# A change to a kernel

A Trainium2 kernel in raw Bass. Each change is traced through the code before it is run; then its result is given, and at the end why.

## The inputs

From the reference program:

~~~python
kernel_name = 'mk_macaron_d2_jaxref_r8_d14b69'
~~~

The reference program's inputs, by name, type and shape:

~~~text
L0_attn_x: float32 [32, 256, 128]
L0_attn_ln_g: float32 [128]
L0_attn_ln_b: float32 [128]
L0_attn_W_h: float32 [128, 512]
L0_attn_b_h: float32 [512]
L0_attn_W_qk: float32 [128, 128]
L0_attn_b_qk: float32 [128]
L0_attn_os_gamma: float32 [4, 128]
L0_attn_os_beta: float32 [4, 128]
L0_attn_rel_emb: float32 [32, 1]
L0_attn_W_out: float32 [256, 128]
L0_attn_b_out: float32 [128]
L0_ffn_w1: float32 [512, 128]
L0_ffn_b1: float32 [512]
L0_ffn_w2: float32 [128, 512]
L0_ffn_b2: float32 [128]
L1_attn_Wq: float32 [128, 1024]
L1_attn_Wk: float32 [128, 1024]
L1_attn_Wv: float32 [128, 1024]
L1_attn_Wg: float32 [128, 1024]
L1_attn_bg: float32 [1024]
L1_attn_Wo: float32 [1024, 128]
L1_ffn_router_w: float32 [128, 8]
L1_ffn_router_b: float32 [8]
L1_ffn_w_c_fc: float32 [8, 128, 512]
L1_ffn_b_c_fc: float32 [8, 1, 512]
L1_ffn_w_gate: float32 [8, 128, 512]
L1_ffn_b_gate: float32 [8, 1, 512]
L1_ffn_w_c_proj: float32 [8, 512, 128]
L1_ffn_b_c_proj: float32 [8, 1, 128]
~~~

## The kernel

This version passes the check below. Parts that the changes do not touch are left out, as marked.

~~~python
from contextlib import ExitStack
import numpy as np
import concourse.bass as bass
from concourse import mybir
F32 = mybir.dt.float32
BF16 = mybir.dt.bfloat16
U32 = mybir.dt.uint32
F32R = mybir.dt.float32r
ALU = mybir.AluOpType
ACT = mybir.ActivationFunctionType
AX = mybir.AxisListType
P = 128
BATCHES, SEQ, DIM = 32, 256, 128
TILES = SEQ // P
# ... lines 15 to 17 left out
FFN_HID = 512
FC = FFN_HID // P
GROUP = 32
HID = 256
EC = HID // P
BUCKETS = 32
HEADS, DIM_HEAD = 16, 64
INNER = HEADS * DIM_HEAD
PAIRS = INNER // P
EXPERTS, TOP_K = 8, 2
CAP = int(1.2 * TOP_K * SEQ // EXPERTS)
MOE_HID = 512
MC = MOE_HID // P
# ... lines 31 to 34 left out
NEWTON = 3
PIECES = 1 + NEWTON
AHEAD = 56
AHEAD_ATTENTION = 44
X_PART = 16
KNOWN = 2
LANDED = 4
class Signal:
    def __init__(self, core, name, per=1, credit=0):
        self.sem = core.sem(name)
        self.per, self.credit = per, credit * per
    def at(self, b, lag=0, j=None):
        j = self.per - 1 if j is None else j
        return b * self.per + (lag * self.per + j + 1 + self.credit)
class Core:
    def __init__(self, nc, ctx):
        self.nc, self.ctx, self.stage = nc, ctx, "all"
        self.whole = ctx
        self.taken, self.spent = [], []
    def sb(self, name, shape, dt=F32):
        return self.ctx.enter_context(self.nc.sbuf_tensor(f"{self.stage}_{name}", shape, dt))
    def banks(self, n=8):
        return [self.ctx.enter_context(self.nc.psum_tensor(f"{self.stage}_bank{i}", [P, 512], F32))
# ... lines 58 to 72 left out
def setup_stage(k, d):
    nc = k.nc
    with ExitStack() as ctx:
        outer, k.ctx, k.stage = k.ctx, ctx, "setup"
        w1 = k.sb("w1", [P, FC, DIM])
        w2 = k.sb("w2", [P, 1, FFN_HID])
# ... lines 79 to 85 stand in the diff
        xv = d["x"].rearrange("b (t p) d -> p (b t) d", p=P)
        w_in = k.sem("ffn_w_in")
        k.b_in = k.dma_sem("ffn_b_in")
        prepared = k.sem("prepared")
        signs = k.sem("signs")
        chain = Chain(k, "vector_chain")
        bin_ready = k.sem("bin_ready")
        wt_ps = k.sem("wT_in_psum")
        wt_done = k.sem("weights_ready")
        with nc.Block() as block:
            @block.sync
            def _(sp):
                sp.dma_start(k.ident[:, :], d["ident"]).then_inc(w_in, 16)
                sp.dma_start(w1[:, :, :], d["w1"].rearrange("(c p) d -> p c d", p=P)).then_inc(w_in, 16)
                sp.dma_start(w2[:, 0, :], d["w2"]).then_inc(w_in, 16)
# ... lines 101 to 103 left out
            def _(pool):
                nc.gpsimd.memset(k.zeros[:, :], 0.0).then_inc(prepared, 1)
                nc.gpsimd.iota(k.slot_ids[:, :], [[1, EXPERTS * CAP]], base=1, channel_multiplier=0,
                               allow_small_or_imprecise_dtypes=True).then_inc(prepared, 1)
                nc.gpsimd.iota(k.batch_row[:, :, :].rearrange("p (b t) h -> p b (t h)", t=TILES), [[CAP, BATCHES], [0, TILES * TOP_K]], base=-1,
                               channel_multiplier=0, allow_small_or_imprecise_dtypes=True).then_inc(prepared, 1)
            @block.scalar
            def _(act):
                act.wait_ge(w_in, 48)
# ... lines 113 to 124 stand in the diff
                    pe.wait_ge(bin_ready, i + 1)
                    for c in range(FC):
                        last = nc.tensor.transpose(bank[i][:, c * P:(c + 1) * P], bin_w[:, i, c * P:(c + 1) * P], k.ident[:, :])
                    last.then_inc(wt_ps, 1)
            @block.vector
            def _(dve):
                def link(ins):
                    chain.link(dve, ins)
                nc.vector.memset(k.x[:, BATCHES * TILES:, :], 0.0).then_inc(prepared, 1)
                nc.vector.memset(k.stats[:, BATCHES * TILES:, :], 0.0).then_inc(prepared, 1)
                dve.wait_ge(w_in, 48)
                link(nc.vector.tensor_reduce(absum[:, 0:FC], w1[:, :, :], AX.X, ALU.add, apply_absolute_value=True))
                link(nc.vector.tensor_reduce(absum[:, FC:FC + 1], w2[:, :, :], AX.X, ALU.add, apply_absolute_value=True))
# ... lines 138 to 153 stand in the diff
        self.sem, self.n = k.sem(name), 0
    def link(self, dve, ins):
        self.n += 1
        ins.then_inc(self.sem, 1)
        dve.wait_ge(self.sem, self.n)
class Norm:
    def __init__(self, k, i):
        self.k, self.roots = k, 1
        self.mean = k.sb(f"mean{i}", [P, X_TILES])
        self.var = k.sb(f"var{i}", [P, 2, X_TILES])
        self.tmp = k.sb(f"norm_tmp{i}", [P, 2, X_TILES])
        self.r = k.sb(f"rstd{i}", [P, 2, X_TILES])
        self.rstd, self.rstd2 = self.r[:, 0, :], self.r[:, 1, :]
    def moments(self, dve, chain, lo, hi):
        nc, st, c = self.k.nc, self.k.stats, slice(lo, hi)
        mean, d, v = self.mean[:, c], self.tmp[:, 0, c], self.var[:, 0, c]
# ... lines 170 to 180 left out
    def newton(self, dve, chain, lo, hi):
# ... lines 182 to 184 left out
        chain.link(dve, nc.vector.tensor_tensor(tmp, tmp, v, ALU.mult))
        chain.link(dve, nc.vector.scalar_tensor_tensor(r, tmp, 1.5, r, ALU.add, ALU.mult))
    def columns(self, dve, chain, lo, hi):
        self.moments(dve, chain, lo, hi)
        for _ in range(NEWTON):
            self.newton(dve, chain, lo, hi)
    def piece(self, dve, chain, lo, hi, n):
        if n == 0:
# ... lines 193 to 225 stand in the diff
    nc.gpsimd.tensor_tensor(k.wv1[:, :, 0:DIM_HEAD], k.wv[:, :].rearrange("p (h d) -> p h d", d=DIM_HEAD),
                            last_row[:, :].rearrange("p (h d) -> p h d", d=DIM_HEAD), ALU.subtract).then_inc(done, 1)
    nc.gpsimd.tensor_copy(k.wv1[:, :, DIM_HEAD:], k.ident[:, None, P - 1:P].broadcast_to([P, HEADS, 1])).then_inc(done, 1)
    pool.wait_ge(done, 2)
class RouteAhead:
    TKE = TOP_K * EXPERTS
    def __init__(self, k, batches, norm, steps, tiles, experts, ps, rows, room=None):
        self.k, self.nc, self.batches, self.norm, self.rows = k, k.nc, batches, norm, rows
        self.first, self.every, self.lags = steps
        self.tiles, self.experts = tiles, experts
        self.xT_bank, self.logits_bank, self.counts_bank, self.sent = ps
        if room is None:
            self.xn = k.sb("route_xn", [P, TILES, DIM])[:, :, :]
            self.xT = k.sb("route_xT", [P, TILES, DIM])[:, :, :]
        else:
            self.xn, self.xT = room
        self.hots = 1 if room is not None else 2
        self.parts = k.sb("route_parts", [P, 2, 2, TILES, DIM], F32R)
        self.hot = k.sb("route_hot", [P, self.hots, TILES, EXPERTS * CAP], F32R)
        self.logits = k.sb("route_logits", [P, TILES, EXPERTS])
        self.top = k.sb("route_top", [P, TILES, 8])
        self.top_at = k.sb("route_top_at", [P, TILES, 8], U32)
        self.top_atf = k.sb("route_top_atf", [P, TILES, TOP_K])
        self.mask = k.sb("route_mask", [P, TILES, TOP_K, EXPERTS], BF16)
        self.masked = k.sb("route_masked", [P, TILES, TOP_K, EXPERTS])
        self.pos = k.sb("route_pos", [P, TILES, TOP_K])
        self.base = k.sb("route_row_base", [P, TILES, TOP_K])
        self.over = k.sb("route_over", [P, TILES, TOP_K])
        self.slot = k.sb("route_slot", [P, TILES, TOP_K])
        self.xn_ready = k.sem("route_xn_ready")
        self.step = k.sem("route_split_step")
        self.split_done = k.sem("route_parts_ready")
        self.xT_ps = k.sem("route_xT_in_psum")
        self.xT_sb = k.sem("route_xT_ready")
        self.logits_ps = k.sem("route_logits_in_psum")
        self.logits_sb = k.sem("route_logits_read")
        self.counts_sb = k.sem("route_counts_read")
        self.chain = Chain(k, "route_chain")
        self.chosen = k.sem("route_chosen")
        self.mask_sb = k.sem("route_mask_ready")
        self.count_ps = k.sem("route_count_in_psum")
        self.routed = k.sem("route_slots_ready")
        self.hot_first = k.sem("route_first_choice_hot")
        self.hot_sb = k.sem("route_hot_ready")
        self.sent_ps = k.sem("route_sent_in_psum")
        self.sent_sb = k.sem("route_rows_ready")
    def at(self, what, turn):
        n = turn - self.first - self.lags[what]
        return n // self.every if n >= 0 and n % self.every == 0 and n // self.every < self.batches else None
    def last_turn(self):
        return self.first + self.every * (self.batches - 1) + max(self.lags.values())
    def on_gpsimd(self, pool, turn):
# ... lines 278 to 280 left out
        if n is not None:
# ... lines 282 to 285 left out
            nc.gpsimd.tensor_copy(high, self.xn).then_inc(self.step, 1)
            pool.wait_ge(self.step, n + 1)
            nc.gpsimd.tensor_tensor(low, self.xn, high, ALU.subtract).then_inc(self.split_done, 1)
# ... lines 289 to 297 left out
    def on_tensor(self, pe, turn):
# ... lines 299 to 327 left out
        for h, (lo, hi) in enumerate(self.experts):
# ... lines 329 to 341 left out
    def on_scalar(self, act, turn):
        nc = self.nc
        for g, tiles in enumerate(self.tiles):
            n = self.at(f"copy{g}", turn)
            if n is not None:
                act.wait_ge(self.xT_ps, len(self.tiles) * n + g + 1)
                if n:
                    act.wait_ge(self.logits_ps, n)
                nc.scalar.copy(self.xT[:, tiles[0]:tiles[-1] + 1, :],
                               self.xT_bank[:, 0:len(tiles) * P].rearrange("p (t n) -> p t n", t=len(tiles))).then_inc(self.xT_sb, 1)
        for h, (lo, hi) in enumerate(self.experts):
            n = self.at(f"land{h}", turn)
            if n is not None:
                act.wait_ge(self.sent_ps, len(self.experts) * n + h + 1)
                nc.scalar.copy(self.rows[:, lo:hi, n * CAP:(n + 1) * CAP],
                               self.sent[:, 0:(hi - lo) * CAP].rearrange("p (e s) -> p e s", e=hi - lo)).then_inc(self.sent_sb, 1)
    def banks_read(self, pe, turn):
        for what, done, per, g in [("copy0", self.xT_sb, 1, 0), ("choose", self.logits_sb, 1, 0), ("assign", self.counts_sb, 1, 0),
                                   ("land0", self.sent_sb, 2, 0), ("land1", self.sent_sb, 2, 1)]:
# ... lines 361 to 363 left out
    def read_psum(self, dve, turn):
        nc, k = self.nc, self.k
        n = self.at("choose", turn)
        if n is not None:
            dve.wait_ge(self.logits_ps, n + 1)
            nc.vector.tensor_tensor(self.logits[:, :, :], self.logits_bank.rearrange("p (t e) -> p t e", t=TILES),
                                    k.b_router[:, None, :].broadcast_to([P, TILES, EXPERTS]), ALU.add).then_inc(self.logits_sb, 1)
        n = self.at("assign", turn)
        if n is not None:
            dve.wait_ge(self.count_ps, n + 1)
            nc.vector.tensor_tensor(self.masked[:, :, :, :].rearrange("p t k e -> p (t k e)"), self.counts_bank,
                                    self.mask[:, :, :, :].rearrange("p t k e -> p (t k e)"), ALU.mult).then_inc(self.counts_sb, 1)
    def on_vector(self, dve, turn):
        nc, k = self.nc, self.k
        def link(ins):
            self.chain.link(dve, ins)
# ... lines 380 to 397 left out
        if n is not None:
# ... lines 399 to 403 left out
            nc.vector.tensor_tensor(self.mask[:, :, :, :].rearrange("p t k e -> p (t k) e"),
                                    k.iota_experts[:, None, :].broadcast_to([P, TILES * TOP_K, EXPERTS]),
                                    self.top_atf[:, :, :].rearrange("p t k -> p (t k)")[:, :, None].broadcast_to([P, TILES * TOP_K, EXPERTS]),
                                    ALU.is_equal).then_inc(self.mask_sb, 1)
# ... lines 408 to 410 left out
        if n is not None:
# ... lines 412 to 419 left out
            nc.vector.scalar_tensor_tensor(k.take_at[:, n * TILES:(n + 1) * TILES, :], p, float(CAP), self.base[:, :, :], ALU.min, ALU.add)
            nc.vector.scalar_tensor_tensor(self.slot[:, :, :], p, float(CAP), o, ALU.min, ALU.add).then_inc(self.routed, 1)
        for t in range(TILES):
            n = self.at(f"hot{t}", turn)
            if n is not None:
                dve.wait_ge(self.hot_first, TILES * n + t + 1)
                dve.wait_ge(self.routed, n + 1)
                hot = self.hot[:, n % self.hots, t, :]
# ... lines 428 to 433 stand in the diff
def ffn_stage(k, name, d, first=False, route=0):
    nc = k.nc
    with ExitStack() as ctx:
        outer, k.ctx, k.stage = k.ctx, ctx, name
        norm, ahead = k.norms
        ahead.roots = 2 if first else 1
# ... lines 440 to 452 stand in the diff
        xT_sb = Signal(k, "x_parts_ready")
# ... lines 454 to 461 stand in the diff
        wv1_done = k.sem("wv_less_last_row_ready") if first else None
        last_row = k.sb("wv_last_row", [P, INNER]) if first else None
        def rows(p):
            return k.x[:, p * DT:(p + 1) * DT, :]
        with nc.Block() as block:
            @block.sync
            def _(sp):
                for spent in k.spent:
                    sp.sem_clear(spent)
                if first:
                    sp.dma_start(k.pos_bias[:, :], d["off_block"]).then_inc(k.rest_in, 16)
                    sp.dma_start(k.rel[:, :], d["rel"].rearrange("n o -> o n").broadcast_to([P, BUCKETS])).then_inc(k.rest_in, 16)
                    for dst, src in k.resident:
                        sp.dma_start(dst, src).then_inc(k.rest_in, 16)
                    sp.dma_start(last_row[:, :], k.wv_last_row).then_inc(k.last_row_in, 16)
# ... lines 477 to 520 stand in the diff
                def own_norm(b):
                    if first:
                        if b < 4 or 8 <= b < 12:
                            part = b // 8
                            if b % 8 == 0:
                                dve.wait_ge(k.x_in[KNOWN + part], 16)
                            for t in range(2 * TILES):
                                i = X_PART * (KNOWN + part) + 2 * TILES * (b % 8) + t
                                last = nc.vector.bn_stats(k.stats[:, i, :], k.x[:, i, :])
                            if b % 8 == 3:
                                last.then_inc(late, 1)
                                dve.wait_ge(late, 2 + part)
                        elif b < 16:
                            part, piece = b // 8, b % 8 - 4
                            lo = X_PART * (KNOWN + part)
                            norm.piece(dve, chain, lo, X_TILES if part else lo + X_PART, piece)
# ... lines 537 to 550 stand in the diff
                    if route:
                        routing.read_psum(dve, b)
                        routing.on_vector(dve, b)
                for p in range(2):
                    normalise(p)
                    low_part(p)
                normalise(2)
# ... lines 558 to 573 stand in the diff
                    nc.vector.tensor_copy(k.tri[:, :], k.tri_in[:, :]).then_inc(late, 1)
                    nc.vector.memset(k.ones[:, :], 1.0).then_inc(late, 1)
                    nc.vector.tensor_scalar(k.bg_half[:, :], k.bg[:, :], 0.5, None, ALU.mult).then_inc(late, 1)
                    dve.wait_ge(late, 6)
# ... lines 578 to 619 stand in the diff
                    act.wait_ge(k.b_in, 32)
                def high_part(p):
                    act.wait_ge(xT_ps.sem, xT_ps.at(p))
                    if p >= 2:
                        act.wait_ge(h_ps.sem, h_ps.at(p - 2))
                    nc.scalar.copy(parts[:, p % 2, 0, :], bank[ROWS_T][:, :]).then_inc(high_sb.sem, 1)
                def gelu(p):
                    if p >= 2:
# ... lines 628 to 646 stand in the diff
        k.norms.reverse()
        k.leave(outer)
def gau_stage(k, name):
    nc = k.nc
    with ExitStack() as ctx:
        outer, k.ctx, k.stage = k.ctx, ctx, name
        norm, ahead = k.norms
        ahead.roots = 1
        chain = Chain(k, "norm_chain")
# ... lines 656 to 673 left out
        bank = k.banks()
        QK, V, GATE, KV, T, OUT, SIM, LQ = range(8)
        scales = k.sem("residual_scales")
        z_ready = Signal(k, "z_ready")
        spread = Signal(k, "residual_spread", per=TILES)
# ... lines 679 to 701 left out
        summed = Signal(k, "x_updated", credit=1)
        stat = Signal(k, "stats_done")
        with nc.Block() as block:
            @block.sync
            def _(sp):
# ... lines 707 to 709 left out
                sp.dma_start(flat, k.zeros[:, None, :].broadcast_to([P, ROWS * DIM // P // 512, 512])).then_inc(k.zeroed, 16)
# ... lines 711 to 806 left out
            def _(act):
# ... lines 808 to 816 left out
                def quadratic_key(b, lag):
                    act.wait_ge(qk_sb.sem, qk_sb.at(b, lag))
                    act.wait_ge(sim_ps.sem, sim_ps.at(b, lag - 1))
                    nc.scalar.activation(quad_kT[:, :], qkT[:, :], ACT.Identity, bias=k.os_beta[:, 2:3],
                                         scale=k.os_gamma[:, 2:3]).then_inc(qk_head.sem, 1)
# ... lines 822 to 829 left out
                def silu_gate(b, lag, par, first=False):
# ... lines 831 to 833 left out
                    for c in range(EC):
                        last = nc.scalar.activation(gateT[:, par, c, :], bank[GATE][:, c * SEQ:(c + 1) * SEQ], ACT.Silu,
                                                    bias=k.b_gate[:, c:c + 1])
# ... lines 837 to 888 left out
            def _(dve):
# ... lines 890 to 899 left out
                def normalise(b, lag):
                    dve.wait_ge(z_ps.sem, z_ps.at(b, lag - 1))
                    for t in range(TILES):
                        last = norm.apply(z[:, t, :], b, lag, t, norm.rstd2)
                    last.then_inc(z_ready.sem, 1)
# ... lines 905 to 978 left out
def lin_stage(k, name, route):
    nc = k.nc
    UNITS, HU, OUTS, HALVES = 4, 512, 2 * TILES * 2, 2
    DH1 = DIM_HEAD + 1
    SCALE = float(DIM_HEAD) ** -0.5
    with ExitStack() as ctx:
        outer, k.ctx, k.stage = k.ctx, ctx, name
        norm, ahead = k.norms
        ahead.roots = 1
        chain = Chain(k, "norm_chain")
        xn = k.sb("xn", [P, TILES, DIM])
# ... lines 990 to 1002 left out
        bank = k.banks()
        room = (k.landed[:, 0, :, 0, :], k.landed[:, 1, 0, :, :])
        routing = RouteAhead(k, route, ahead, LINEAR_AHEAD, [(0, 1)], [(0, 4), (4, 8)],
# ... lines 1006 to 1008 left out
        late = k.sem("late_rows_added")
# ... lines 1010 to 1023 left out
        o_ps = Signal(k, "heads_in_psum", per=OUTS, credit=1)
        o_sb = Signal(k, "heads_ready", per=OUTS, credit=1)
# ... lines 1026 to 1028 left out
        summed = Signal(k, "x_updated", credit=1)
        stat = Signal(k, "stats_done")
        with nc.Block() as block:
# ... lines 1032 to 1177 left out
            def _(act):
# ... lines 1179 to 1205 left out
                def gates(b, lag, j):
# ... lines 1207 to 1209 left out
                    for i in range(2):
                        c = 2 * j + i
                        last = nc.scalar.activation(tanh[:, c, :], bank[(j + 2) % UNITS][:, i * SEQ:(i + 1) * SEQ], ACT.Tanh,
                                                    bias=k.bg_half[:, c:c + 1], scale=0.5)
# ... lines 1214 to 1291 left out
            def _(dve):
                for s in (o_sb, oT_sb, summed):
                    dve.sem_inc(s.sem, s.credit)
                def normalise(b, lag):
                    dve.wait_ge(xT_ps.sem, xT_ps.at(b, lag - 1))
                    if not (isinstance(b, int) and b + lag == 0):
                        dve.wait_ge(xn1_ready.sem, xn1_ready.at(b, lag - 1))
                    for t in range(TILES):
                        last = norm.apply(xn[:, t, :], b, lag, t)
                    last.then_inc(xn_ready.sem, 1)
# ... lines 1302 to 1331 left out
                def update(b):
# ... lines 1333 to 1335 left out
                    dve.wait_ge(summed.sem, summed.at(b))
                    for t in range(TILES):
                        last = stats_of(k, b, t)
                    last.then_inc(stat.sem, 1)
# ... lines 1340 to 1379 left out
                dve.wait_ge(stat.sem, stat.at(route - 1))
                ahead.columns(dve, chain, 0, TILES * route)
                for b in range(LINEAR_FROM, BATCHES - 1):
                    if b == AHEAD // TILES:
                        dve.wait_ge(stat.sem, stat.at(AHEAD // TILES - 1))
# ... lines 1385 to 1393 left out
                dve.wait_ge(stat.sem, stat.at(BATCHES - 1))
        k.norms.reverse()
        k.leave(outer)
class Plan:
    def __init__(self, chunks, route_step, combine_in):
# ... lines 1399 to 1405 stand in the diff
                                "assign": 3, "first": 3, "hot0": 4, "hot1": 4, "send0": 4, "land0": 5, "send1": 5, "land1": 6}
ROUTE_LAGS = {"norm": 0, "transpose": 1, "router": 2, "mask": 3, "count": 4, "assign": 5, "hot0": 8, "hot1": 9,
              "send0": 10, "send1": 11}
SENDS = "send0", "send1"
GATHER_LEAD = 5
EXPERT_ROWS = BATCHES * CAP
# ... lines 1412 to 1414 left out
class Chunk:
    def __init__(self, sizes, n):
        self.n = n
        first = sum(sizes[:n])
        self.batches = list(range(first, first + sizes[n]))
        self.first, self.width = first * CAP, sizes[n] * CAP
        self.whole = self.width // P
        self.left = self.width - self.whole * P
        self.blocks = self.whole + (self.left > 0)
        self.stores = (self.whole > 0) + (self.left > 0)
class Carried:
    def __init__(self, k, batches, not_gathered, last_kept, gather_rows, add_rows):
        self.k, self.batches, self.not_gathered = k, batches, not_gathered
        self.last_kept, self.gather_rows, self.add_rows = last_kept, gather_rows, add_rows
    def gather(self, pool):
        for kept, at in self.last_kept:
# ... lines 1431 to 1433 left out
    def combine(self, dve, b, late):
        n = 3 * (b - self.batches[0])
        def link(ins):
            ins.then_inc(late, 1)
            dve.wait_ge(late, n + 1)
        self.add_rows(b, link, late)
        dve.wait_ge(late, n + 2)
        for t in range(TILES):
            last = stats_of(self.k, b, t)
        last.then_inc(late, 1)
        dve.wait_ge(late, n + 3)
def moe_stage(k, name, how, out=None):
# ... lines 1446 to 1448 left out
    plan = [Chunk(sizes, n) for n in range(len(sizes))]
    UNITS = len(plan) * EXPERTS
    WIDE = max(c.width for c in plan)
    BLOCKS = max(c.blocks for c in plan)
    XN, PARTS = 3, 3
    TKE = TOP_K * EXPERTS
    FC, GATE, SENT, OUT, ROUTE = 0, 2, 4, 5, 6
    LOGITS, COUNTS = SEQ, SEQ + 64
    with ExitStack() as ctx:
        outer, k.ctx, k.stage = k.ctx, ctx, name
        norm, ahead = k.norms
        ahead.roots = 1
        norm_chain = Chain(k, "norm_chain")
        xn = k.sb("xn", [P, XN, TILES, DIM])
# ... lines 1463 to 1469 left out
        mask = k.sb("mask", [P, 2, TILES, TOP_K, EXPERTS], BF16)
        masked = k.sb("masked", [P, 2, TILES, TOP_K, EXPERTS])
        gap = k.sb("gap", [P, 2, TILES, 1])
        th = k.sb("tanh_gap", [P, 2, TILES, 1])
        pos = k.sb("pos", [P, 2, TILES, TOP_K])
        base = k.sb("row_base", [P, 2, TILES, TOP_K])
# ... lines 1476 to 1483 stand in the diff
        act_in = k.sb("act", [P, 2, MC, BLOCKS * P])
        expert_out = k.sb("expert_out", [P, 2, BLOCKS, DIM])
        bank = k.banks()
        xn_ready = k.sem("xn_ready")
        step = k.sem("split_step")
# ... lines 1489 to 1492 left out
        chain = k.sem("route_chain")
# ... lines 1494 to 1513 left out
        stored = k.dma_sem("stored") if out is not None else None
# ... lines 1515 to 1520 left out
        def slots_of(c):
# ... lines 1522 to 1528 left out
            if c.n:
                first, gap_of = how.combine_in[c.n]
# ... lines 1531 to 1557 left out
        with nc.Block() as block:
            @block.sync
            def _(sp):
                for spent in k.spent:
                    sp.sem_clear(spent)
                dst = k.rows_out.rearrange("(e s) d -> e s d", e=EXPERTS)
# ... lines 1564 to 1573 left out
                def store(c):
                    lo, hi = c.batches[0], c.batches[-1] + 1
# ... lines 1576 to 1587 left out
            def _(pool):
                steps = [0]
                def link(ins):
                    steps[0] += 1
                    ins.then_inc(step, 1)
                    pool.wait_ge(step, steps[0])
                def split(b):
# ... lines 1595 to 1636 left out
            def _(pe):
# ... lines 1638 to 1644 left out
                def router(b):
# ... lines 1646 to 1651 left out
                def count(b):
# ... lines 1653 to 1673 left out
                def up(i, j):
                    c, e = unit(i)
                    n = i * MC + j
                    if j == 0 and e % 4 == 0:
                        pe.wait_ge(sent_sb, 2 * c.batches[-1] + 1 + e // 4)
                    if n >= 2:
                        pe.wait_ge(fc_sb, n - 1)
                    nc.tensor.matmul(bank[FC + j % 2][:, 0:c.width], k.w_fc[:, e, j * P:(j + 1) * P],
                                     rows[c.n][:, e, 0:c.width], start=True, stop=True).then_inc(fc_ps, 1)
                    if n >= 2:
                        pe.wait_ge(prod_sb, n - 1)
                    nc.tensor.matmul(bank[GATE + j % 2][:, 0:c.width], k.w_gate[:, e, j * P:(j + 1) * P],
                                     rows[c.n][:, e, 0:c.width], start=True, stop=True).then_inc(gate_ps, 1)
# ... lines 1687 to 1718 left out
            def _(act):
# ... lines 1720 to 1737 left out
                def bias_fc(i, j):
# ... lines 1739 to 1743 left out
                    nc.scalar.activation(fc[:, j, 0:c.width], bank[FC + j % 2][:, 0:c.width], ACT.Identity,
                                         bias=k.b_fc[:, e * MC + j:e * MC + j + 1]).then_inc(fc_sb, 1)
# ... lines 1746 to 1768 left out
            def _(dve):
                links = [0]
                def link(ins):
                    links[0] += 1
                    ins.then_inc(chain, 1)
                    dve.wait_ge(chain, links[0])
                def normalise(b):
                    if b >= XN:
                        dve.wait_ge(split_done, b - XN + 1)
                        dve.wait_ge(xT_ps, b - XN + 1)
                    for t in range(TILES):
                        last = norm.apply(xn[:, b % XN, t, :], b, 0, t)
                    last.then_inc(xn_ready, 1)
                def choose(b):
# ... lines 1783 to 1809 left out
                def assign(b):
# ... lines 1811 to 1901 left out
def program(nc, d):
    with ExitStack() as ctx:
        k = Core(nc, ctx)
        k.x = k.sb("x", [P, X_TILES, DIM])
        k.stats = k.sb("stats", [P, X_TILES, 6])
        k.norms = [Norm(k, i) for i in range(2)]
        k.ident = k.sb("ident", [P, P])
# ... lines 1909 to 1915 left out
        k.rest_in = k.dma_sem("rest_in")
# ... lines 1917 to 1934 left out
        k.rows_out = nc.dram_tensor("rows_out", (ROWS, DIM), F32, kind="Internal").ap()
        k.slot_ids = k.sb("slot_ids", [P, EXPERTS * CAP])
        k.zeroed = k.dma_sem("zeroed")
# ... lines 1938 to 1944 left out
        k.carried = None
        k.gap_ahead = k.sb("gap_ahead", [P, FIRST_PLAN.chunks[0] * TILES])
        last_needed, k.resident = k.resident, []
        with ExitStack() as early:
# ... lines 1949 to 1959 stand in the diff
            k.zeros = k.sb("zeros", [P, 512])
            k.buckets = k.sb("buckets", [P, GROUP])
            k.tri_in = k.sb("tri_in", [P, P])
            k.ln_g = load("ln_g", [P, 1])
# ... lines 1964 to 1973 left out
            k.resident += last_needed + [(k.buckets[:, :], d["bucket_onehot"]), (k.tri_in[:, :], d["tri"])]
            k.rest_n = 16 * (len(k.resident) + 2)
            setup_stage(k, d)
            ffn_stage(k, "ffn0", d, first=True)
# ... lines 1978 to 1984 stand in the diff
            k.ctx = pair
            k.rows_ahead = k.sb("rows_ahead", [P, EXPERTS, LAST_PLAN.chunks[0] * CAP])
            lin_stage(k, "lin4", LAST_PLAN.chunks[0])
            moe_stage(k, "moe5", LAST_PLAN, d["out"])
def device_inputs(v):
    def rows(a):
        return np.ascontiguousarray(np.broadcast_to(a[None, :], (P, a.shape[0])))
    def columns(a):
        return np.ascontiguousarray(a.reshape(-1, P).T)
    def chunks(a):
# ... lines 1995 to 2030 left out
~~~

## The check

Each version is built for the chip and then run in the instruction-level simulator with its race detector on. The run must end, and the outputs must be finite and agree with the reference within bounds. A version can fail by a data race, a semaphore race, a deadlock, NaN or inf, wrong values, a read of memory that it has not written, or a refusal by the build. The simulator fills memory that was never written with NaN and refuses most reads of bytes that still belong to an earlier tile. The race detector takes semaphore waits and drains, with what follows from them, as order. Queue order serves between TensorE's matmuls and transposes, except in the row-tile case below; on another engine it does not order a compute instruction's write after an earlier compute instruction's read, whatever the distance. It also counts as data races, when nothing orders them, two engines on one PSUM bank and 32-partition quadrant, reads included; two matmuls from different row tiles of one tiling mode into one bank and quadrant; and two Pool instructions in which different Q7 cores both read or both write the same 16 partitions, the cores being counted from each operand's start partition. A wait on an engine's compute instruction covers its earlier compute instructions. Most reads of SBUF or PSUM bytes last written under another tensor's name are refused, padding included.

## Change 1, to the kernel above

~~~diff
--- before.py
+++ after.py
@@ -79,7 +79,6 @@
         absum = k.sb("absum", [P, FC + 1])
         alpha = k.alpha
         sgn = k.sb("sign", [P, 2, 512])
-        dif = k.sb("dif", [P, 2, 512])
         bin_w = k.sb("bin_w", [P, 2, 512])
         bank = k.banks(2)
         k.x_in = [k.dma_sem(f"x_in{i}") for i in range(4)]
@@ -113,12 +112,13 @@
                 nc.scalar.activation(sgn[:, 0, :], w1[:, :, :].rearrange("p c d -> p (c d)"), ACT.Sign).then_inc(signs, 1)
                 nc.scalar.activation(sgn[:, 1, :], w2[:, 0, :], ACT.Sign).then_inc(signs, 1)
                 act.dma_start(k.b1[:, :], d["b1"]).then_inc(k.b_in, 16)
-                act.dma_start(k.b2[:, :], d["b2"]).then_inc(k.b_in, 16)
+                act.dma_start(k.b2[:, :], d["b2"][0:1, :].rearrange("o d -> d o")).then_inc(k.b_in, 16)
                 for i in range(KNOWN, 4):
                     act.dma_start(k.x[:, X_PART * i:X_PART * (i + 1), :], xv[:, X_PART * i:X_PART * (i + 1), :]).then_inc(k.x_in[i], 16)
                 for i, wt in enumerate((k.w1T, k.w2T)):
                     act.wait_ge(wt_ps, i + 1)
                     nc.scalar.copy(wt[:, :, :].rearrange("p c d -> p (c d)"), bank[i][:, :]).then_inc(wt_done, 1)
+                nc.scalar.copy(k.w2_whole[:, :, :].rearrange("p c d -> p (c d)"), bank[1][:, SPLIT * P:]).then_inc(wt_done, 1)
             @block.tensor
             def _(pe):
                 for i in range(2):
@@ -138,16 +138,16 @@
                 link(nc.vector.tensor_scalar(alpha[:, 0:FC], absum[:, 0:FC], 1.0 / DIM, None, ALU.mult))
                 link(nc.vector.tensor_scalar(alpha[:, FC:], absum[:, FC:], 1.0 / FFN_HID, None, ALU.mult))
                 dve.wait_ge(signs, 2)
-                link(nc.vector.scalar_tensor_tensor(dif[:, 1, :], sgn[:, 1, :], alpha[:, FC:], w2[:, 0, :], ALU.mult, ALU.subtract))
-                nc.vector.tensor_copy(bin_w[:, 0, :], sgn[:, 0, :]).then_inc(bin_ready, 1)
-                nc.vector.tensor_tensor(bin_w[:, 1, :], w2[:, 0, :], dif[:, 1, :], ALU.add).then_inc(bin_ready, 1)
+                for i in range(2):
+                    nc.vector.tensor_copy(bin_w[:, i, :], sgn[:, i, :]).then_inc(bin_ready, 1)
+                nc.vector.tensor_scalar(k.out_scale[:, :], alpha[:, FC:], 0.5, None, ALU.mult).then_inc(prepared, 1)
                 for i in range(KNOWN):
                     dve.wait_ge(k.x_in[i], 16)
                     for t in range(X_PART * i, X_PART * (i + 1)):
                         last = nc.vector.bn_stats(k.stats[:, t, :], k.x[:, t, :])
                 link(last)
                 k.norms[0].columns(dve, chain, 0, X_PART * KNOWN)
-                dve.wait_ge(prepared, 5)
+                dve.wait_ge(prepared, 6)
         k.leave(outer)
 class Chain:
     def __init__(self, k, name):
@@ -193,33 +193,38 @@
             self.moments(dve, chain, lo, hi)
         else:
             self.newton(dve, chain, lo, hi)
-    def apply(self, dst, b, lag, t, rstd=None):
+    def apply(self, dst, b, lag, t, rstd=None, engine=None):
         i = b * TILES + (lag * TILES + t)
         r = self.rstd if rstd is None else rstd
         nc = self.k.nc
-        return nc.vector.tensor_scalar(dst, self.k.x[:, i, :], self.mean[:, i:i + 1] if isinstance(i, int) else self.mean[:, bass.ds(i, 1)],
+        return (engine or nc.vector).tensor_scalar(dst, self.k.x[:, i, :], self.mean[:, i:i + 1] if isinstance(i, int) else self.mean[:, bass.ds(i, 1)],
                                        r[:, i:i + 1] if isinstance(i, int) else r[:, bass.ds(i, 1)], ALU.subtract, ALU.mult)
 def x_of(k, b, lag=0, n=TILES):
     i = b * TILES + lag * TILES
     return k.x[:, i:i + n, :] if isinstance(i, int) else k.x[:, bass.ds(i, n), :]
 def stats_of(k, b, t):
     return k.nc.vector.bn_stats(k.stats[:, b * TILES + t, :], k.x[:, b * TILES + t, :])
-def group_bias(k, pool, step):
-    nc = k.nc
-    n = 0
-    pool.wait_ge(k.rest_in, k.rest_n)
-    nc.gpsimd.memset(k.bias_sum[:, :], 0.0).then_inc(step, 1)
-    for i in range(BUCKETS):
-        nc.gpsimd.tensor_scalar(k.bias_one[:, i % 2, :], k.buckets[:, :], float(i), k.rel[:, i:i + 1], ALU.is_equal, ALU.mult).then_inc(step, 1)
-        n += 2
-        pool.wait_ge(step, n)
-        nc.gpsimd.tensor_tensor(k.bias_sum[:, :], k.bias_sum[:, :], k.bias_one[:, i % 2, :], ALU.add).then_inc(step, 1)
-    n += 1
-    pool.wait_ge(step, n)
-    for q in range(P // GROUP):
-        s = slice(q * GROUP, (q + 1) * GROUP)
-        nc.gpsimd.tensor_scalar(k.pos_bias[s, s], k.bias_sum[s, :], float(DIM) ** 0.5, None, ALU.mult).then_inc(step, 1)
-    pool.wait_ge(step, n + P // GROUP)
+class GroupBias:
+    def __init__(self, k, step):
+        self.k, self.step, self.n = k, step, 0
+    def add(self, pool, lo, hi):
+        k, nc = self.k, self.k.nc
+        if lo == 0:
+            pool.wait_ge(k.rest_in, k.rest_n)
+            nc.gpsimd.memset(k.bias_sum[:, :], 0.0).then_inc(self.step, 1)
+        for i in range(lo, hi):
+            nc.gpsimd.tensor_scalar(k.bias_one[:, i % 2, :], k.buckets[:, :], float(i), k.rel[:, i:i + 1], ALU.is_equal, ALU.mult).then_inc(self.step, 1)
+            self.n += 2
+            pool.wait_ge(self.step, self.n)
+            nc.gpsimd.tensor_tensor(k.bias_sum[:, :], k.bias_sum[:, :], k.bias_one[:, i % 2, :], ALU.add).then_inc(self.step, 1)
+    def spread(self, pool):
+        k, nc = self.k, self.k.nc
+        self.n += 1
+        pool.wait_ge(self.step, self.n)
+        for q in range(P // GROUP):
+            s = slice(q * GROUP, (q + 1) * GROUP)
+            nc.gpsimd.tensor_scalar(k.pos_bias[s, s], k.bias_sum[s, :], float(DIM) ** 0.5, None, ALU.mult).then_inc(self.step, 1)
+        pool.wait_ge(self.step, self.n + P // GROUP)
 def weights_less_last_row(k, pool, last_row, done):
     nc = k.nc
     pool.wait_ge(k.last_row_in, 16)
@@ -428,6 +433,8 @@
                 nc.vector.scalar_tensor_tensor(hot, k.slot_ids[:, :], self.slot[:, t, 1:2], hot,
                                                ALU.is_equal, ALU.add).then_inc(self.hot_sb, 1)
 DUO = 2
+SPLIT = 3
+ON_SCALAR = 1
 TURNS = BATCHES // DUO
 DT = DUO * TILES
 DS = DUO * SEQ
@@ -440,13 +447,17 @@
         chain = Chain(k, "norm_chain")
         xn = k.sb("xn", [P, DT, DIM])
         parts = k.sb("x_parts", [P, 2, 2, DS], F32R)
-        hT = k.sb("hT", [P, 2, FC, DS])
+        hT = k.sb("hT", [P, SPLIT, DS])
+        h_whole = k.sb("h_whole", [P, 2, FC - SPLIT, DS])
+        h_high_of = k.sb("h_high", [P, 2, SPLIT, DS], F32R)
+        h_low_of = k.sb("h_low", [P, SPLIT, DS], F32R)
+        outT = k.zeros if route else k.sb("outT", [P, DS])
         bank = k.banks(8 if route else 6)
         ROWS_T, OUT = 4, 5
         routing = RouteAhead(k, route, ahead, TURNS_AHEAD, [(0, 1)], [(0, 4), (4, 8)],
                              (bank[6][:, 0:SEQ], bank[6][:, SEQ:SEQ + TILES * EXPERTS],
                               bank[6][:, SEQ + 64:SEQ + 64 + TILES * TOP_K * EXPERTS], bank[7]),
-                             k.rowsT[:, 0, :, :]) if route else None
+                             k.rowsT[:, :, :]) if route else None
         xn_ready = Signal(k, "xn_ready")
         xT_ps = Signal(k, "xT_in_psum")
         high_sb = Signal(k, "high_part_ready")
@@ -454,8 +465,13 @@
         h_ps = Signal(k, "h_in_psum", per=FC)
         h_sb = Signal(k, "gelu_ready", per=FC)
         o_ps = Signal(k, "out_in_psum")
-        biased = Signal(k, "bias_added") if route else None
-        summed = Signal(k, "x_updated", per=1 if route else 2)
+        half_xn = Signal(k, "xn_of_gpsimd_ready")
+        h_high = Signal(k, "gelu_high_ready", per=SPLIT - ON_SCALAR)
+        h_high_act = Signal(k, "gelu_high_of_scalar_ready")
+        h_low = Signal(k, "gelu_low_ready", per=SPLIT)
+        o_sb = Signal(k, "out_columns_ready")
+        back_ps = Signal(k, "out_rows_in_psum")
+        summed = Signal(k, "x_updated")
         stat = Signal(k, "stats_done")
         late = k.sem("late_constants") if first else None
         bias_step = k.sem("bias_step") if first else None
@@ -477,44 +493,58 @@
                     sp.wait_ge(k.rest_in, k.rest_n)
             @block.gpsimd
             def _(pool):
-                if first:
-                    group_bias(k, pool, bias_step)
-                    weights_less_last_row(k, pool, last_row, wv1_done)
-                def bias(p):
+                group_bias = GroupBias(k, bias_step) if first else None
+                def normalise(p):
                     pool.wait_ge(xn_ready.sem, xn_ready.at(p))
-                    nc.gpsimd.tensor_tensor(rows(p), rows(p), k.b2_half[:, None, :].broadcast_to([P, DT, DIM]),
-                                            ALU.add).then_inc(biased.sem, 1)
-                if route:
-                    for p in range(2):
-                        bias(p)
-                    for p in range(TURNS):
-                        if p + 2 < TURNS:
-                            bias(p + 2)
+                    for t in range(TILES, DT):
+                        last = norm.apply(xn[:, t, :], 0, 0, p * DT + t, engine=nc.gpsimd)
+                    last.then_inc(half_xn.sem, 1)
+                def gelu_high(p):
+                    for c in range(ON_SCALAR, SPLIT):
+                        pool.wait_ge(h_sb.sem, h_sb.at(p, 0, c))
+                        nc.gpsimd.tensor_copy(h_high_of[:, p % 2, c, :], hT[:, c, :]).then_inc(h_high.sem, 1)
+                for p in range(3):
+                    normalise(p)
+                gelu_high(0)
+                for p in range(TURNS):
+                    if p + 1 < TURNS:
+                        gelu_high(p + 1)
+                    if p + 3 < TURNS:
+                        normalise(p + 3)
+                    if first and p >= 5:
+                        group_bias.add(pool, BUCKETS * (p - 5) // (TURNS - 5), BUCKETS * (p - 4) // (TURNS - 5))
+                    if route:
                         for s in range(DUO):
                             routing.on_gpsimd(pool, DUO * p + s)
+                if first:
+                    group_bias.spread(pool)
+                    weights_less_last_row(k, pool, last_row, wv1_done)
             @block.vector
             def _(dve):
                 def normalise(p):
                     if p:
                         dve.wait_ge(xT_ps.sem, xT_ps.at(p - 1))
-                    for t in range(DT):
+                    for t in range(TILES):
                         last = norm.apply(xn[:, t, :], 0, 0, p * DT + t)
                     last.then_inc(xn_ready.sem, 1)
                 def low_part(p):
                     dve.wait_ge(high_sb.sem, high_sb.at(p))
                     nc.vector.tensor_tensor(parts[:, p % 2, 1, :], bank[ROWS_T][:, :], parts[:, p % 2, 0, :], ALU.subtract).then_inc(xT_sb.sem, 1)
+                def gelu_low(p):
+                    if p:
+                        dve.wait_ge(o_ps.sem, o_ps.at(p - 1))
+                    for c in range(SPLIT):
+                        if c < ON_SCALAR:
+                            dve.wait_ge(h_high_act.sem, h_high_act.at(p))
+                        else:
+                            dve.wait_ge(h_high.sem, h_high.at(p, 0, c - ON_SCALAR))
+                        nc.vector.tensor_tensor(h_low_of[:, c, :], hT[:, c, :], h_high_of[:, p % 2, c, :], ALU.subtract).then_inc(h_low.sem, 1)
                 def add_out(p):
-                    dve.wait_ge(o_ps.sem, o_ps.at(p))
-                    if route:
-                        dve.wait_ge(biased.sem, biased.at(p))
-                    nc.vector.scalar_tensor_tensor(rows(p), bank[OUT][:, :].rearrange("p (t d) -> p t d", t=DT), 0.5,
-                                                   rows(p), ALU.mult, ALU.add).then_inc(summed.sem, 1)
-                def add_bias(p):
-                    dve.wait_ge(summed.sem, summed.at(p, 0, 0))
-                    if not route:
-                        nc.vector.tensor_tensor(rows(p), rows(p), k.b2_half[:, None, :].broadcast_to([P, DT, DIM]),
-                                                ALU.add).then_inc(summed.sem, 1)
-                        dve.wait_ge(summed.sem, summed.at(p, 0, 1))
+                    dve.wait_ge(back_ps.sem, back_ps.at(p))
+                    nc.vector.tensor_tensor(rows(p), rows(p), bank[OUT][:, :].rearrange("p (t d) -> p t d", t=DT),
+                                            ALU.add).then_inc(summed.sem, 1)
+                def stats(p):
+                    dve.wait_ge(summed.sem, summed.at(p))
                     for t in range(DT):
                         last = nc.vector.bn_stats(k.stats[:, p * DT + t, :], k.x[:, p * DT + t, :])
                     last.then_inc(stat.sem, 1)
@@ -537,14 +567,14 @@
                     elif b < PIECES:
                         norm.piece(dve, chain, AHEAD, X_TILES, b)
                 def next_norm(b):
-                    if route and 3 <= b < 3 + PIECES:
-                        if b == 3:
+                    if route and 5 <= b < 5 + PIECES:
+                        if b == 5:
                             dve.wait_ge(stat.sem, stat.at(route // DUO - 1))
-                        ahead.piece(dve, chain, 0, TILES * route, b - 3)
-                    if 0 <= b - (BATCHES - 5) < PIECES:
-                        if b == BATCHES - 5:
-                            dve.wait_ge(stat.sem, stat.at(b // DUO))
-                        ahead.piece(dve, chain, TILES * route, AHEAD, b - (BATCHES - 5))
+                        ahead.piece(dve, chain, 0, TILES * route, b - 5)
+                    if 0 <= b - (BATCHES - 3) < 3:
+                        if b == BATCHES - 3:
+                            dve.wait_ge(stat.sem, stat.at(AHEAD // DT - 1))
+                        ahead.piece(dve, chain, TILES * route, AHEAD, b - (BATCHES - 3))
                 def beside(b):
                     own_norm(b)
                     next_norm(b)
@@ -558,16 +588,21 @@
                 if first:
                     dve.wait_ge(k.b_in, 32)
                     nc.vector.tensor_scalar(k.b2_half[:, :], k.b2[:, :], 0.5, None, ALU.mult).then_inc(late, 1)
-                    dve.wait_ge(late, 1)
                 for p in range(TURNS):
+                    gelu_low(p)
+                    if p:
+                        add_out(p - 1)
                     if p + 3 < TURNS:
                         normalise(p + 3)
                     if p + 2 < TURNS:
                         low_part(p + 2)
                     beside(DUO * p)
-                    add_out(p)
-                    add_bias(p)
+                    if p:
+                        stats(p - 1)
                     beside(DUO * p + 1)
+                ahead.piece(dve, chain, TILES * route, AHEAD, 3)
+                add_out(TURNS - 1)
+                stats(TURNS - 1)
                 dve.wait_ge(stat.sem, stat.at(TURNS - 1))
                 if first:
                     dve.wait_ge(k.rest_in, k.rest_n)
@@ -578,42 +613,58 @@
             @block.tensor
             def _(pe):
                 def transpose(p):
+                    pe.wait_ge(half_xn.sem, half_xn.at(p))
                     pe.wait_ge(xn_ready.sem, xn_ready.at(p))
                     if p:
                         pe.wait_ge(xT_sb.sem, xT_sb.at(p - 1))
                     for t in range(DT):
                         last = nc.tensor.transpose(bank[ROWS_T][:, t * P:(t + 1) * P], xn[:, t, :], k.ident[:, :])
                     last.then_inc(xT_ps.sem, 1)
-                def up(p):
+                def up(p, chunks):
                     pe.wait_ge(xT_sb.sem, xT_sb.at(p))
-                    for c in range(FC):
+                    for c in chunks:
                         if p:
                             pe.wait_ge(h_sb.sem, h_sb.at(p - 1, 0, c))
                         for j in range(2):
                             last = nc.tensor.matmul(bank[c][:, :], k.w1T[:, c, :], parts[:, p % 2, j, :], start=(j == 0), stop=(j == 1))
                         last.then_inc(h_ps.sem, 1)
                 def down(p):
+                    pe.wait_ge(h_sb.sem, h_sb.at(p))
                     if p:
-                        pe.wait_ge(summed.sem, summed.at(p - 1, 0, 0))
-                    pe.wait_ge(h_sb.sem, h_sb.at(p))
+                        pe.wait_ge(summed.sem, summed.at(p - 1))
+                    for c in range(SPLIT, FC):
+                        nc.tensor.matmul(bank[OUT][:, :], k.w2_whole[:, c - SPLIT, :], h_whole[:, p % 2, c - SPLIT, :], start=(c == SPLIT), stop=False)
+                    for c in range(SPLIT):
+                        pe.wait_ge(h_low.sem, h_low.at(p, 0, c))
+                        nc.tensor.matmul(bank[OUT][:, :], k.w2T[:, c, :], h_high_of[:, p % 2, c, :], start=False, stop=False)
+                        last = nc.tensor.matmul(bank[OUT][:, :], k.w2T[:, c, :], h_low_of[:, c, :], start=False, stop=(c == SPLIT - 1))
+                    last.then_inc(o_ps.sem, 1)
+                def back(p):
+                    pe.wait_ge(o_sb.sem, o_sb.at(p))
                     for t in range(DT):
-                        for c in range(FC):
-                            last = nc.tensor.matmul(bank[OUT][:, t * DIM:(t + 1) * DIM], hT[:, p % 2, c, t * P:(t + 1) * P],
-                                                    k.w2T[:, c, :], start=(c == 0), stop=(c == FC - 1))
-                    last.then_inc(o_ps.sem, 1)
+                        last = nc.tensor.transpose(bank[OUT][:, t * P:(t + 1) * P], outT[:, t * P:(t + 1) * P], k.ident[:, :])
+                    last.then_inc(back_ps.sem, 1)
                 transpose(0)
                 transpose(1)
-                up(0)
+                up(0, range(FC))
                 for p in range(TURNS):
                     if p + 2 < TURNS:
                         transpose(p + 2)
                     if p + 1 < TURNS:
-                        up(p + 1)
+                        up(p + 1, range(2))
+                    if p:
+                        back(p - 1)
+                    if p + 1 < TURNS:
+                        up(p + 1, range(2, FC))
                     if route:
                         routing.on_tensor(pe, DUO * p)
                     down(p)
                     if route:
                         routing.on_tensor(pe, DUO * p + 1)
+                if route:
+                    for b in range(BATCHES, routing.last_turn() + 1):
+                        routing.on_tensor(pe, b)
+                back(TURNS - 1)
             @block.scalar
             def _(act):
                 if first:
@@ -628,19 +679,34 @@
                         act.wait_ge(o_ps.sem, o_ps.at(p - 2))
                     for c in range(FC):
                         act.wait_ge(h_ps.sem, h_ps.at(p, 0, c))
-                        nc.scalar.activation(hT[:, p % 2, c, :], bank[c][:, :], ACT.Gelu, bias=k.b1[:, c:c + 1],
-                                             scale=k.alpha[:, c:c + 1]).then_inc(h_sb.sem, 1)
+                        if p and c < SPLIT:
+                            act.wait_ge(h_low.sem, h_low.at(p - 1, 0, c))
+                        nc.scalar.activation(hT[:, c, :] if c < SPLIT else h_whole[:, p % 2, c - SPLIT, :], bank[c][:, :], ACT.Gelu,
+                                             bias=k.b1[:, c:c + 1], scale=k.alpha[:, c:c + 1]).then_inc(h_sb.sem, 1)
+                    if ON_SCALAR:
+                        act.wait_ge(h_sb.sem, h_sb.at(p, 0, 0))
+                        nc.scalar.copy(h_high_of[:, p % 2, 0, :], hT[:, 0, :]).then_inc(h_high_act.sem, 1)
+                def out_columns(p):
+                    act.wait_ge(o_ps.sem, o_ps.at(p))
+                    nc.scalar.activation(outT[:, :], bank[OUT][:, :], ACT.Identity, bias=k.b2_half[:, 0:1],
+                                         scale=k.out_scale[:, 0:1]).then_inc(o_sb.sem, 1)
                 high_part(0)
                 high_part(1)
                 gelu(0)
+                if first:
+                    act.wait_ge(late, 1)
                 for p in range(TURNS):
+                    if p:
+                        out_columns(p - 1)
                     if p + 2 < TURNS:
                         high_part(p + 2)
+                    if route:
+                        routing.on_scalar(act, DUO * p)
                     if p + 1 < TURNS:
                         gelu(p + 1)
                     if route:
-                        routing.on_scalar(act, DUO * p)
                         routing.on_scalar(act, DUO * p + 1)
+                out_columns(TURNS - 1)
                 if route:
                     for b in range(BATCHES, routing.last_turn() + 1):
                         routing.on_scalar(act, b)
@@ -1399,7 +1465,7 @@
         self.chunks, self.route_step, self.combine_in = chunks, route_step, combine_in
 FIRST_PLAN = Plan((4, 5, 5, 5, 5, 5, 3), (5, 5, 5, 5, 5, 9), (None, (11, 5), (11, 5), (11, 5), (11, 5), (11, 5), (16, 5)))
 LAST_PLAN = Plan((4, 5, 5, 5, 5, 5, 3), (5, 5, 5, 5, 5, 9), (None, (11, 5), (11, 5), (11, 5), (11, 5), (11, 5), (15, 4)))
-TURNS_AHEAD = 7, 5, {"norm": 0, "transpose0": 1, "split": 1, "copy0": 2, "router": 2, "choose": 2, "mask": 3, "count": 4, "assign": 4,
+TURNS_AHEAD = 8, 5, {"norm": 0, "transpose0": 1, "split": 1, "copy0": 2, "router": 2, "choose": 2, "mask": 3, "count": 4, "assign": 4,
                      "first": 5, "hot0": 6, "hot1": 7, "send0": 8, "land0": 9, "send1": 9, "land1": 10}
 LINEAR_FROM = 16
 LINEAR_AHEAD = LINEAR_FROM, 3, {"norm": 0, "transpose0": 0, "split": 0, "copy0": 1, "router": 1, "choose": 2, "mask": 2, "count": 2,
@@ -1476,8 +1542,8 @@
         over = k.sb("over", [P, 2, TILES, TOP_K])
         slot = k.sb("slot", [P, 2, TILES, TOP_K])
         prob, take_at, landed = k.prob, k.take_at, k.landed
-        rowsT = k.rowsT if out is None else k.sb("rowsT", [P, 2, EXPERTS, WIDE])
-        rows = [(rowsT[:, 0, :, :] if out is None else k.rows_ahead) if c.n == 0 else rowsT[:, c.n % 2, :, :] for c in plan]
+        rowsT = [k.rowsT if out is None else k.sb("rowsT0", [P, EXPERTS, WIDE]), k.sb("rowsT1", [P, EXPERTS, WIDE])]
+        rows = [(rowsT[0] if out is None else k.rows_ahead) if c.n == 0 else rowsT[c.n % 2] for c in plan]
         th_ahead = k.sb("tanh_gap_ahead", [P, OWN * TILES])
         tanh_ahead = k.sem("tanh_of_ahead_ready")
         fc = k.sb("fc", [P, MC, WIDE])
@@ -1949,11 +2015,13 @@
             k.ctx = early
             k.w1T = k.sb("w1_signT", [P, FC, P], F32R)
             k.alpha = k.sb("alpha", [P, FC + 1])
-            k.w2T = k.sb("w2T", [P, FC, DIM])
+            k.w2T = k.sb("w2_signT", [P, FC, DIM], F32R)
+            k.w2_whole = k.sb("w2_sign_wholeT", [P, FC - SPLIT, DIM])
+            k.out_scale = k.sb("out_scale", [P, 1])
             k.pos_bias = k.sb("pos_bias", [P, P])
-            k.b2_half = k.sb("b2_half", [P, DIM])
+            k.b2_half = k.sb("b2_half", [P, 1])
             k.b1 = k.sb("b1", [P, FC])
-            k.b2 = k.sb("b2", [P, DIM])
+            k.b2 = k.sb("b2", [P, 1])
             k.rel = k.sb("rel", [P, BUCKETS])
             k.bias_one = k.sb("bias_one", [P, 2, GROUP])
             k.bias_sum = k.sb("bias_sum", [P, GROUP])
@@ -1978,7 +2046,7 @@
             gau_stage(k, "gau1")
             with ExitStack() as pair:
                 k.ctx = pair
-                k.rowsT = k.sb("rowsT", [P, 2, EXPERTS, max(FIRST_PLAN.chunks) * CAP])
+                k.rowsT = k.sb("rowsT", [P, EXPERTS, max(FIRST_PLAN.chunks) * CAP])
                 ffn_stage(k, "ffn2", d, route=FIRST_PLAN.chunks[0])
                 moe_stage(k, "moe3", FIRST_PLAN)
         with ExitStack() as pair:
~~~

### Trace

1. Hunks in order.
 - Setup buffers: `dif` (4 KiB) goes.
 - Setup ACT: `k.b2` loads a column; a third copy fills `k.w2_whole` from `bank[1]`, incrementing `wt_done`.
 - Setup DVE: both `bin_w` halves are signs; `k.out_scale` is written; `prepared` is awaited at 6.
 - `apply` takes an engine; `GroupBias` is cut into pieces.
 - ffn buffers: `hT` single, `h_whole`, `h_high_of`, `h_low_of`, `outT` (`k.zeros` when routing). `k.rowsT` loses its halves dimension.
 - ffn semaphores: `half_xn`, `h_high`, `h_high_act`, `h_low`, `o_sb`, `back_ps`; `biased` goes, `summed` has per=1.
 - Pool, DVE, PE and ACT loops of the ffn change; `next_norm` is shifted.
 - `TURNS_AHEAD` starts at 8; moe takes a list of rowsT; program changes weight shapes.

2. Setup counts. `prepared` receives 3 from Pool, 2 from the DVE memsets and 1 from `out_scale`: 6. `bin_ready` still gets two. `alpha` is linked before `out_scale` reads it, and `dve.wait_ge(signs, 2)` precedes the copies. The `w2_whole` copy follows `act.wait_ge(wt_ps, 2)` and reads columns 384..511, matching [P, 1, 128].

3. Arithmetic. `w2T[:, c, :]` is [hidden, d], so the `down` output is [d, token], and alpha is per d, the partition. `out_columns` gives 0.5·alpha·sum + b2/2. `back` transposes four 128-column blocks into [token, d], and `add_out` adds them to `rows(p)`. The old 0.5 factor is not applied twice. Signs are exact in F32R; high plus low rebuilds chunks 0..2; chunk 3 runs in F32 on both operands. One group starts at `start=(c == SPLIT)` and closes at c=2 low, in bank 5, 512 columns.

4. `xn`. Does Pool overwrite tiles 2..3 while PE transposes the previous turn? Pool waits `xn_ready.at(p)`, and DVE reached that only after `xT_ps.at(p - 1)`. PE waits both `half_xn` and `xn_ready`. For late `x` parts in ffn0, turn 8 is normalised at p=5, after DVE waited `x_in` at b=0 and finished its pieces at b=7; turn 12 is normalised at p=9, after b=15. Pool inherits this through `xn_ready`.

5. `hT`, single-buffered. gelu(p) writes chunk c<3 after `h_low.at(p - 1, 0, c)`. That DVE subtraction itself waited for the Pool or ACT high copy, so all readers are finished. Chunk 0: ACT waits `h_sb.at(p, 0, 0)` before copying.
 `h_high_of[p % 2]` was last read by `down(p-2)`; gelu(p) waited `o_ps.at(p - 2)`, and Pool follows `h_sb`. The same wait covers `h_whole`. `h_low_of` is rewritten after `o_ps.at(p - 1)`.
 `h_high` counts 2 a turn for c=1,2 and `h_low` 3 a turn; the indices agree.

6. Bank OUT. Engines take turns: `down(p)` (PE), `out_columns(p)` after `o_ps`, `back(p)` after `o_sb`, `add_out(p)` after `back_ps`, and `down(p+1)` after `summed.at(p)`. No two meet on the bank. `outT` is rewritten after `o_ps.at(p+1)`, an increment on a PE matmul issued after `back(p)`; matmuls complete in order, so the read has ended.

7. Can the loops block? At p=0 PE runs transpose(2), up(1), then down(0), which needs `h_low` of turn 0; DVE issues that first. ACT gelu(1) needs up(1) and `h_low(0)`. Pool gelu_high(1) follows gelu(1), then normalise(3), needed by PE at p=1. At p=1 ACT out_columns(0) needs down(0); PE back(0) needs it; DVE add_out(0) follows gelu_low(1), whose inputs came from gelu(1). DVE normalise(4) needs xT_ps(3), which PE issues first. A middle turn p repeats this with no backward wait. At p=15, down(15) needs summed(14), produced by add_out(14) after gelu_low(15); then out_columns(15), back(15) and add_out(15) follow each other.

8. Routing turns. First is 8, every 5, four batches: batch 3 starts at 23. PE `send1` falls on 32, ACT `land0` 32, `land1` 33; `last_turn()` is 8+15+10=33, and both PE and ACT have tails through 33. DVE `hot1` ends at 30 and Pool `first` at 28, inside the loops. Could PE `router` wait for ACT `copy0` of the same even turn? `on_scalar(DUO * p)` now precedes gelu(p+1), and the ACT work before it needs only PE work already issued. An odd turn follows gelu(p+1), whose `h_low(p)` is produced at the start of DVE turn p. The bodies of `on_tensor` and `banks_read` are left out.

9. Norm pieces. `ahead.piece` at b=5 waits stat.at(1); stats(1) is issued at p=2 between beside(4) and beside(5). Pieces end at b=8, before routing's norm in that same `beside`. At b=29 the wait is stat.at(13), issued at p=14 just before. Pieces 0..2 run at 29..31 and piece 3 after the loop. All increments precede their DVE waits.

10. `late`. ACT waits 1; the first increment is the `b2_half` write, later ones are on the same DVE queue. Total remains 6. `GroupBias`: the memset makes 1, each bucket adds 2, `n` reaches 64, `spread` waits 65, then 69. Ranges 32·(p−5)//11 run from 0 to 32 and only p=5 has lo=0. The two-slot `bias_one` is protected because bucket i's wait covers bucket i−1's add.

11. Space in ffn2: hidden buffers grow from 16384 to 28672 bytes (6144+4096+12288+6144), +12288. `rowsT` shrinks by 8·380·4 = 12160. `w2_whole` adds 512 and `out_scale` 4; `b2` and `b2_half` drop 508 each. The net is about −370 before padding. ffn0 grows about 14 KiB but has neither `rowsT` nor the routing buffers. moe splits the same rowsT total in two.

12. `k.zeros` as `outT`. It was memset in setup and gau1 issues a DMA reading it, `.then_inc(k.zeroed, 16)`. ffn2 writes it at out_columns(0). Is that DMA awaited before then? The lines after it in gau1 are left out, so whether a `zeroed` wait stands there cannot be read; a missing one would be a data race. The name stays `zeros`, and no printed line reads it for zeros after gau1.

13. Legality. Pool touches only SBUF in `normalise` and `gelu_high`; the Trainium skill's PSUM page bars it from PSUM, and PSUM is read here by ACT and DVE. `add_out` has one PSUM input. Pool operands all start at partition 0 over 128 partitions, so cores keep to their own partitions.

14. Weighing. No printed line yields a certain fault. The riskiest new hidden-data access is the single `hT`, closed by `act.wait_ge(h_low.sem, h_low.at(p - 1, 0, c))`; the remaining exposure is the unseen wait for the DMA on `k.zeros`. The forecast is a pass, with a data race as the leading alternative.

Verdict before the run: it passes the check (chance of passing: 70 in 100).

### Result

The version failed with a data race.

~~~text
RaceCondition: Single-core race (core 0)
WRITE(all_zeros) without proper synchronization with prior op READ(all_zeros) that updates all_zeroed to 16, but this WRITE only waited on all_zeroed >= 0. The prior op is SDMA packets on HWDGE queue of SP (qSPDynamicHW) engines 0,1,2,3,4,5,6,7,8,9,10,11,12,13,14,15 (#35 on engine 0).
Prior Instruction I-1819 :  SP DMACopy out=[dt.float32@rows_out_set:[[512, 4864], [1, 1], [1, 512]]] in=[dt.float32@all_zeros_set:[[512, 128], [0, 38], [1, 512]]] queue=qSPDynamicHW mode=Copy oob_is_err=True cce_op=AluOpType.bypass single_packet=False ant_dge_precooked=False  update:S[all_zeroed]+=16
Current Instruction I-4269 : ACT Activation wait:S[ffn2_out_in_psum]>=1 out=[dt.float32@all_zeros_set:[[512, 128], [1, 512]]] in=[dt.float32@ffn2_bank5_set:[[512, 128], [1, 512]], dt.float32@all_b2_half_set:[[1, 128], [1, 1]], dt.float32@all_out_scale_set:[[1, 128], [1, 1]], 0] func=ActivationFunctionType.Identity  update:S[ffn2_out_columns_ready]++1
~~~

## Trying a fix

Step 12 found it: `all_zeroed` reaches 16 when the gau1 copy I-1819 has read `all_zeros`, but ACT's I-4269 writes it as `outT` having waited only for 0. ACT needs that count before `out_columns(0)`; a separate buffer would cost space.

~~~diff
--- before.py
+++ after.py
@@ -696,4 +696,6 @@
                 if first:
                     act.wait_ge(late, 1)
+                if route:
+                    act.wait_ge(k.zeroed, 16)
                 for p in range(TURNS):
                     if p:
~~~

The full 16 means that all engines of the DMA have read `k.zeros`, and every later ACT write of `outT` follows the wait in program order. The DMA was issued in gau1, so ffn2 cannot block on it unless left-out code clears `k.zeroed`, which is unlikely. No space is added. The remaining risk is a later fault hidden by this one, in the routing turns or in the moe buffers. Chance of passing: 83 in 100.

The patched version passed the check.

The pass confirms that the missing order was that of the DMA's read before ACT's write; the patched version was not run on a chip. The patch cures the fault and keeps `k.zeros` as `outT`. It gives up only the freedom of ACT to start its loop over the turns while that DMA is unfinished. That no left-out line clears `k.zeroed` first was a guess, and the run bears it out.

## Why change 1 failed

Issuing a DMA does not mean that it has finished reading. The Trainium skill's DMA page gives the completion semaphore, at its full increment, as the ordering available. Before the change, the printed code wrote `k.zeros` only in setup, so no printed write of it had to wait for the DMA's read.

On a chip, a late read would put ffn2 values into `rows_out` instead of zeros. The DMA starts in gau1, a whole stage earlier, so an overlap is probably rare, but nothing excludes it. Chip outcome: not run.

The trace in hindsight. Step 12 reached the exact place: "Is that DMA awaited before then?" It named a missing wait as a data race, then left the question open, and step 14 made `hT` the riskiest access and forecast a pass.

The printed code leaned the other way. The source had no evident need for protection before the change; what needs `k.zeroed` is the destination, and the printed use of `rows_out` is in `moe_stage`, after ffn2. The printed ACT path to `out_columns` waits `xT_ps`, `h_ps`, `h_low`, `h_sb`, `o_ps` and, for `first` only, `k.b_in` and `late`. None is `k.zeroed`, and the diff adds no such wait. The patched version adds it under `if route:`.

Step 6 closed `outT` only against the transposes of `back`, treating it as a private buffer. The roughly 370 bytes saved in step 11 hold on recount. Step 13 is too broad in saying that all Pool operands start at partition 0 over 128 partitions: `GroupBias.spread` works on `k.pos_bias[s, s]` and `k.bias_sum[s, :]` in slices of 32 partitions, and it is the waits on `self.step` before and after that order those instructions.

To carry over. When a change reuses an existing buffer as scratch, list every earlier access to it, the DMAs that read it as a source included, and find what orders each before the new write; for a DMA that is in most cases, as in this one, a wait for its full semaphore count, on the path to that write. A wait that protects only the DMA's destination may come later than that write.
